# A change to a kernel

A Trainium2 kernel in raw Bass. Each change is traced through the code before it is run; then its result is given, and at the end why.

## The inputs

From the reference program:

~~~python
kernel_name = 'mk_decoder_postln_d2_seqx_r8_98fb0b'
~~~

The reference program's inputs, by name, type and shape:

~~~text
x: float32 [8, 128, 512]
ctx_4096: float32 [8, 128, 512]
mask_1x1xSxS2_ff0: float32 [1, 1, 128, 128]
L0_attn_w_down: float32 [128, 512]
L0_attn_b_down: float32 [128]
L0_attn_w_up: float32 [512, 128]
L0_attn_b_up: float32 [512]
L0_attn_gate1: float32 []
L0_attn_hy_in_w: float32 [552, 128]
L0_attn_hy_conv_w: float32 [288, 1, 7]
L0_attn_hy_conv_b: float32 [288]
L0_attn_hy_dt_bias: float32 [4]
L0_attn_hy_A_log: float32 [4]
L0_attn_hy_D: float32 [4]
L0_attn_hy_fcD_w: float32 [4, 256]
L0_attn_hy_norm_w: float32 [256]
L0_attn_hy_out_w: float32 [128, 256]
L0_xattn_Wq: float32 [1536, 512]
L0_xattn_Wk: float32 [384, 512]
L0_xattn_Wv: float32 [384, 512]
L0_xattn_Wo: float32 [512, 1536]
L0_ffn_gate_w: int32 [512, 1792]
L0_ffn_gate_z: int32 [4, 1792]
L0_ffn_gate_s: float32 [4, 1792]
L0_ffn_up_w: int32 [512, 1792]
L0_ffn_up_z: int32 [4, 1792]
L0_ffn_up_s: float32 [4, 1792]
L0_ffn_down_w: int32 [1792, 512]
L0_ffn_down_z: int32 [14, 512]
L0_ffn_down_s: float32 [14, 512]
L1_attn_w_qkv: float32 [1536, 512]
L1_attn_b_qkv: float32 [1536]
L1_attn_w_out: float32 [512, 512]
L1_attn_b_out: float32 [512]
L1_xattn_Wq: float32 [4096, 512]
L1_xattn_Wk: float32 [1024, 512]
L1_xattn_Wv: float32 [1024, 512]
L1_xattn_Wo: float32 [512, 4096]
L1_xattn_q_norm_w: float32 [128]
L1_xattn_k_norm_w: float32 [128]
L1_ffn_W: float32 [512, 512]
L1_ffn_b: float32 [512]
L1_ffn_A: float32 [8, 16, 512]
L1_ffn_B: float32 [8, 512, 16]
L1_ffn_router_W: float32 [8, 512]
L1_ffn_router_b: float32 [8]
~~~

## The kernel

This version passes the check below. Parts that the changes do not touch are left out, as marked.

~~~python
import math
from contextlib import ExitStack
import numpy as np
import concourse.bass as bass
from concourse import mybir
from concourse.alu_op_type import AluOpType as ALU
FP32 = mybir.dt.float32
F32R = mybir.dt.float32r
INT32 = mybir.dt.int32
ACT = mybir.ActivationFunctionType
AX = mybir.AxisListType.X
P = 128
B, S, D = 8, 128, 512
KC = D // P
TOK = B * S
HALF = 512
LN_EPS = 1e-5
def bc(ap, axis, shape):
    return ap.unsqueeze(axis).to_broadcast(shape)
def raw(ap):
    return ap.bitcast(FP32)
class Memory:
    def __init__(self, sb):
        self.xtok = sb("xtok", [P, B, D])
        self.xT_hi = sb("xT_hi", [P, KC, TOK], F32R)
        self.xT_lo = sb("xT_lo", [P, KC, TOK], F32R)
        self.cT_hi = sb("cT_hi", [P, KC, TOK], F32R)
        self.cT_lo = sb("cT_lo", [P, KC, TOK], F32R)
        self.ident, self.ones = sb("ident", [P, P]), sb("ones", [P, P])
        self.minus_half = sb("minus_half", [P, 32])
        self.stats, self.meanvar = sb("stats", [P, B, 6]), sb("meanvar", [P, B, 2])
        self.var, self.rstd = sb("var", [P, B]), sb("rstd", [P, B])
        self.norm_bank = None
# ... lines 34 to 42 left out
def three(pe, out, a_hi, a_lo, b_hi, b_lo, first, last):
    pe.matmul(out, a_hi, b_hi, start=first, stop=False)
    pe.matmul(out, a_lo, b_hi, start=False, stop=False)
    return pe.matmul(out, a_hi, b_lo, start=False, stop=last)
# ... lines 47 to 49 left out
def norm_vector(dve, m, s, transposed=True):
# ... lines 51 to 56 left out
    dve.tensor_scalar(m.var[:, :], m.meanvar[:, :, 1], LN_EPS, None, ALU.add).then_inc(s["var"], 1)
# ... lines 58 to 67 left out
def norm_gpsimd(pool, m, s):
    pool.wait_ge(s["var"], 1)
    pool.tensor_tensor(m.rstd[:, :], m.var[:, :], m.minus_half[:, 0:B], ALU.pow).then_inc(s["rstd"], 1)
def norm_tensor(pe, m, s):
    for b in range(B):
        pe.wait_ge(s["x"], b + 1)
        if b >= 2:
            pe.wait_ge(s["lo"], b - 1)
        for c in range(KC):
            last = pe.transpose(m.norm_bank[b % 2][:, c * P:(c + 1) * P], m.xtok[:, b, c * P:(c + 1) * P], m.ident[:, :])
        last.then_inc(s["turned"], 1)
def norm_scalar(act, m, s):
    for b in range(B):
        act.wait_ge(s["turned"], b + 1)
        act.activation(m.xT_hi[:, :, b * P:(b + 1) * P], m.norm_bank[b % 2][:, :].rearrange("p (c n) -> p c n", c=KC),
                       ACT.Copy).then_inc(s["hi"], 1)
DM, DIN, DST, NH, HDIM, TAPS = 128, 256, 16, 4, 64, 7
# ... lines 85 to 93 left out
        def sb(name, shape, dt=FP32):
            return ctx.enter_context(nc.sbuf_tensor("hy_" + name, shape, dt))
        def pb(name, n=HALF):
            return ctx.enter_context(nc.psum_tensor("hy_" + name, [P, n], FP32))
# ... lines 98 to 122 left out
        sp = [sb(f"sp{i}", [P, L * 2 * NH]) for i in range(6)]
# ... lines 124 to 137 left out
        bank = [pb(f"bank{i}") for i in range(6)]
        skip_bank = pb("skip_bank", L * NH)
        m.norm_bank = bank[2:4]
# ... lines 141 to 392 left out
class Attention:
    Q = 4
# ... lines 395 to 397 left out
        self.KEYS = key_tiles * P
# ... lines 399 to 403 left out
        self.LAG = 2
# ... lines 405 to 407 left out
def attention_stage(nc, m, io, sem, a):
    wq, wk, wv, wo = (io[w] for w in a.weights)
    G, HD, KT, T, KEYS, NQ, PARTS, U, CH, LAG, Q = a.G, a.HD, a.KT, a.T, a.KEYS, a.NH, a.PARTS, a.U, a.CH, a.LAG, a.Q
    KCH, QS = a.KCH, a.QS
    KW = 2 * HD if a.normed else HD
    scale = 1.0 / math.sqrt(HD)
    with ExitStack() as ctx:
        def sb(name, shape, dt=FP32):
            return ctx.enter_context(nc.sbuf_tensor(f"{a.tag}_{name}", shape, dt))
        def pb(name):
            return ctx.enter_context(nc.psum_tensor(f"{a.tag}_{name}", [P, HALF], FP32))
        raw_w = sb("raw_w", [P, Q * D])
        raw_q, raw_o = raw_w[:, 0:KC * Q * HD].rearrange("p (c n) -> p c n", c=KC), raw_w[0:HD, :].rearrange("p (h n) -> p h n", h=Q)
        q_hi, q_lo = (sb(n, [P, KC, Q * HD], F32R) for n in ("q_hi", "q_lo"))
        raw_kv, kv_hi, kv_lo = (sb(n, [P, KC, KW], dt) for n, dt in (("raw_kv", FP32), ("kv_hi", F32R), ("kv_lo", F32R)))
        o_hi, o_lo = (sb(n, [HD, Q, D], F32R) for n in ("o_hi", "o_lo"))
        qT = sb("qT", [HD, Q, TOK])
        if a.normed:
            kv = sb("kv", [P, T, 2 * HD])
# ... lines 427 to 430 left out
        kT = sb("kT", [HD, T, P])
        prob = sb("prob", [P, 3, NQ, KEYS])
        prT = sb("prT", [P, 2, NQ * KT, P])
        peak = sb("peak", [P, 3, NQ])
        total = sb("total", [P, 3, NQ])
        inv = sb("inv", [P, 3, NQ])
# ... lines 437 to 447 left out
        score = [pb(f"score{i}") for i in range(2)]
        turn = pb("turn")
        mixed = [pb(f"mixed{i}") for i in range(2)]
        rows = pb("rows")
        proj = [pb(f"proj{i}") for i in range(2)]
        m.norm_bank = proj
# ... lines 454 to 461 left out
        with nc.Block() as block:
# ... lines 463 to 468 left out
                def load(g):
                    sp.wait_ge(s["split_kv"], chunks * g)
                    for n, w in ((0, wk), (1, wv))[0:KW // HD]:
                        sp.dma_start(raw_kv[:, :, n * HD:(n + 1) * HD],
                                     w.rearrange("(c p) n -> p c n", p=P)[:, :, bass.ds(g * HD, HD)]).then_inc(s["ld_kv"], 16)
                    sp.wait_ge(s["split_o"], chunks * g)
                    sp.dma_start(raw_q[:, :, :], wq.rearrange("(c p) n -> p c n", p=P)[:, :, bass.ds(g * Q * HD, Q * HD)]).then_inc(s["ld_q"], 16)
                    sp.wait_ge(s["split_q"], chunks * (g + 1))
                    sp.dma_start(raw_o[:, :, :], wo.rearrange("(g h d) n -> g d h n", h=Q, d=HD)[bass.ds(g, 1), :, :, :]
                                 .rearrange("a d h n -> (a d) h n")).then_inc(s["ld_o"], 16)
# ... lines 479 to 486 left out
                def split(w, hi, lo, n, done, turn, high=s["split_hi"]):
                    one = bc(m.ones[0:w.shape[0], 0:1], 2, [w.shape[0], 1, w.shape[2]])
                    pool.tensor_tensor(hi[:, n:n + 1, :], w[:, n:n + 1, :], one, ALU.mult).then_inc(high, 1)
                    pool.wait_ge(high, turn + 1)
                    pool.tensor_tensor(lo[:, n:n + 1, :], w[:, n:n + 1, :], raw(hi[:, n:n + 1, :]), ALU.subtract).then_inc(done, 1)
# ... lines 492 to 569 left out
                    def scores(u):
                        b, h0 = u // PARTS, (u % PARTS) * NQ
                        if u >= 2:
                            pe.wait_ge(s["masked"] if a.normed else s["exp"], U * g + u - 1)
                        for h in range(NQ):
                            last = pe.matmul(score[u % 2][:, h * KEYS:(h + 1) * KEYS], qT[:, h0 + h, b * P:(b + 1) * P],
                                             kT[:, b * KT:(b + 1) * KT, :].rearrange("p t n -> p (t n)"), start=True, stop=True)
                        last.then_inc(s["score"], 1)
# ... lines 578 to 614 left out
                    def out_rows(b):
                        pe.wait_ge(s["out_lo"], U * g + PARTS * (b + 1))
                        pe.wait_ge(s["add"], B * g + b)
                        for h in range(Q):
                            last = three(pe, rows[:, :], out_hi[:, b % 2, h, :], out_lo[:, b % 2, h, :], o_hi[:, h, :], o_lo[:, h, :],
                                         h == 0, h == Q - 1)
                        last.then_inc(s["rows"], 1)
# ... lines 622 to 665 left out
            def _(act):
                def group(g):
# ... lines 668 to 683 left out
                    for j in range(2 * Q):
# ... lines 685 to 687 left out
                        if a.normed and j in a.TURN:
                            i = a.TURN.index(j)
                            act.wait_ge(s["k_turn"], 2 * g + i + 1)
                            act.activation(kT[:, 4 * i:4 * i + 4, :].rearrange("p t n -> p (t n)"), turn[0:HD, :], ACT.Copy,
                                           scale=nw2[:, :]).then_inc(s["kT"], 1)
# ... lines 693 to 716 left out
            def _(dve):
                def peaks(g, u):
                    b = u // PARTS
                    dve.wait_ge(s["score"], U * g + u + 1)
                    if a.normed:
# ... lines 722 to 729 left out
                        src = prob[:, u % 3, :, :]
                    else:
                        src = score[u % 2][:, :].rearrange("p (h n) -> p h n", h=NQ)
                    dve.tensor_reduce(peak[:, u % 3, :], src, AX, ALU.max, negate=True).then_inc(s["peak"], 1)
# ... lines 734 to 780 left out
                    dve.tensor_tensor(m.xtok[:, b, :], m.xtok[:, b, :], rows[:, :], ALU.add).then_inc(s["add"], 1)
# ... lines 782 to 789 left out
def context_stage(nc, m, io, sem):
    with ExitStack() as ctx:
        cT = ctx.enter_context(nc.sbuf_tensor("cT", [P, KC, TOK], FP32))
        ld, hi, lo = sem("c_ld"), sem("c_hi"), sem("c_lo")
# ... lines 794 to 809 left out
MT = 2
TURNS = INNER // (MT * P)
WIDE = MT * P
def ffn0_stage(nc, m, io, sem):
    with ExitStack() as ctx:
        def sb(name, shape, dt=FP32):
            return ctx.enter_context(nc.sbuf_tensor("ff_" + name, shape, dt))
        def pb(name):
            return ctx.enter_context(nc.psum_tensor("ff_" + name, [P, HALF], FP32))
# ... lines 819 to 829 left out
        rows = [pb(f"rows{i}") for i in range(2)]
        m.norm_bank = gate
# ... lines 832 to 836 left out
        with nc.Block() as block:
            @block.sync
            def _(sp):
                def load(g):
                    sp.wait_ge(s["sub_gu"], g)
                    sp.wait_ge(s["w_gu"], g)
                    cols = bass.ds(g * WIDE, WIDE)
# ... lines 844 to 858 left out
            def _(pool):
                def scale(g):
# ... lines 861 to 864 left out
                def low(g):
# ... lines 866 to 876 left out
            def _(pe):
                def group(g):
                    pe.wait_ge(s["lo_gu"], g + 1)
                    for j in range(CHAINS):
                        half, k = j // MT, j % MT
                        cols = slice(half * HALF, (half + 1) * HALF)
# ... lines 883 to 901 left out
            def _(act):
                def group(g):
                    for j in range(CHAINS + 1):
# ... lines 905 to 907 left out
                        if j:
                            n = j - 1
                            half, k = n // MT, n % MT
# ... lines 911 to 918 left out
            def _(dve):
                def subtract(g):
                    dve.wait_ge(s["ld_gu"], 96 * (g + 1))
                    dve.wait_ge(s["lo_gu"], g)
                    dve.tensor_tensor(gu_w[:, :, :, :], gu_q[:, :, :, :], gu_z[:, :, :, :], ALU.subtract).then_inc(s["sub_gu"], 1)
                    dve.wait_ge(s["ld_dn"], 48 * (g + 1))
                    dve.wait_ge(s["lo_dn"], g)
                    dve.tensor_tensor(dn_w[:, :, :], dn_q[:, :, :], dn_z[:, :, :], ALU.subtract).then_inc(s["sub_dn"], 1)
# ... lines 927 to 930 left out
                def high_dn(g):
                    dve.wait_ge(s["w_dn"], g + 1)
                    dve.wait_ge(s["rows"], B * g)
                    dve.tensor_copy(dn_hi[:, :, :], dn_w[:, :, :]).then_inc(s["hi_dn"], 1)
                def group(g, last):
                    for j in range(CHAINS + 1):
# ... lines 937 to 941 left out
                        if j:
                            n = j - 1
                            half, k = n // MT, n % MT
                            dve.wait_ge(s["h_hi"], CHAINS * g + n + 1)
                            dve.tensor_tensor(h_lo[:, k, half * HALF:(half + 1) * HALF], h[:, n % 2, :],
                                              raw(h_hi[:, k, half * HALF:(half + 1) * HALF]), ALU.subtract).then_inc(s["h_lo"], 1)
                        if j == 1 and not last:
                            subtract(g + 1)
                    if not last:
                        high_gu(g + 1)
                    for b in range(B):
                        dve.wait_ge(s["rows"], B * g + b + 1)
                        dve.wait_ge(s["add"], B * g + b)
                        dve.tensor_tensor(m.xtok[:, b, :], m.xtok[:, b, :], rows[b % 2][:, :], ALU.add).then_inc(s["add"], 1)
                    if not last:
                        high_dn(g + 1)
                subtract(0)
                high_gu(0)
                high_dn(0)
                group(0, False)
                with dve.Fori(1, TURNS - 1) as g:
                    group(g, False)
                group(TURNS - 1, True)
                dve.wait_ge(s["add"], B * TURNS)
                norm_vector(dve, m, n2)
AH = 32
# ... lines 968 to 1195 stand in the diff
def lora_stage(nc, m, io, sem):
    with ExitStack() as ctx:
        def sb(name, shape, dt=FP32):
            return ctx.enter_context(nc.sbuf_tensor("lo_" + name, shape, dt))
        def pb(name):
            return ctx.enter_context(nc.psum_tensor("lo_" + name, [P, HALF], FP32))
        WA = D + P
        w_raw, w_hi, w_lo = (sb(n, [P, KC, WA], dt) for n, dt in (("w_raw", FP32), ("w_hi", F32R), ("w_lo", F32R)))
        b_raw, b_hi, b_lo = (sb(n, [P, D], dt) for n, dt in (("b_raw", FP32), ("b_hi", F32R), ("b_lo", F32R)))
        bias = sb("bias", [P, D])
        r_w = sb("r_w", [P, KC, E_])
        r_b = sb("r_b", [B, E_])
        q_hi, q_lo, q = (sb(n, [P, KC, B]) for n in ("q_hi", "q_lo", "q"))
        lg, pr, wide = sb("lg", [B, E_]), sb("pr", [B, E_]), sb("wide", [B, E_, R_])
        pk, tot, inv = (sb(n, [B, 1]) for n in ("pk", "tot", "inv"))
        route = sb("route", [P, B])
        t = sb("t", [P, B, S])
        t_hi, t_lo = (sb(n, [P, B, S], F32R) for n in ("t_hi", "t_lo"))
        low = [pb(f"low{i}") for i in range(2)]
        rows = [pb(f"rows{i}") for i in range(2)]
        small = pb("small")
        s = {n: sem("lo_" + n) for n in (
            "ld_w", "ld_s", "hi", "lo", "chain", "q", "logits", "lg", "exp", "wide", "route", "low", "t_hi",
            "t_lo", "res", "rows", "add", "stored")}
        n5 = norm_sems(sem, "n5")
        with nc.Block() as block:
            @block.sync
            def _(sp):
                sp.dma_start(r_w[:, :, :], io["r_wT"].rearrange("(c p) n -> p c n", p=P)).then_inc(s["ld_s"], 16)
                sp.dma_start(r_b[:, :], io["r_b"].partition_broadcast(B)).then_inc(s["ld_s"], 16)
                sp.dma_start(bias[:, :], io["f_b"].partition_broadcast(P)).then_inc(s["ld_s"], 16)
                sp.dma_start(w_raw[:, :, D:WA], io["f_aT"].rearrange("(c p) n -> p c n", p=P)).then_inc(s["ld_w"], 16)
                sp.dma_start(w_raw[:, :, 0:D], io["f_wT"].rearrange("(c p) n -> p c n", p=P)).then_inc(s["ld_w"], 16)
                sp.dma_start(b_raw[:, :], io["f_bT"]).then_inc(s["ld_w"], 16)
                for b in range(B):
                    sp.wait_ge(n5["x"], b + 1)
                    sp.dma_start(io["out"][b, :, :], m.xtok[:, b, :]).then_inc(s["stored"], 16)
                sp.wait_ge(s["stored"], 16 * B)
            @block.gpsimd
            def _(pool):
                pool.wait_ge(s["ld_w"], 48)
                pool.wait_ge(s["hi"], 2)
                pool.tensor_tensor(w_lo[:, :, :], w_raw[:, :, :], raw(w_hi[:, :, :]), ALU.subtract).then_inc(s["lo"], 1)
                pool.tensor_tensor(b_lo[:, :], b_raw[:, :], raw(b_hi[:, :]), ALU.subtract).then_inc(s["lo"], 1)
# ... lines 1240 to 1277 left out
                dve.tensor_copy(w_hi[:, :, :], w_raw[:, :, :]).then_inc(s["hi"], 1)
                dve.tensor_copy(b_hi[:, :], b_raw[:, :]).then_inc(s["hi"], 1)
# ... lines 1280 to 1296 left out
                dve.tensor_tensor(m.xtok[:, :, :], m.xtok[:, :, :], bc(bias[:, :], 1, [P, B, D]), ALU.add).then_inc(s["res"], 1)
# ... lines 1298 to 1300 left out
                    dve.tensor_tensor(m.xtok[:, b, :], m.xtok[:, b, :], rows[b % 2][:, :], ALU.add).then_inc(s["add"], 1)
# ... lines 1302 to 1306 left out
        def sb(name, shape, dt=FP32):
            return ctx.enter_context(nc.sbuf_tensor(name, shape, dt))
# ... lines 1309 to 1319 left out
    return np.repeat(np.eye(HC, dtype=np.float32), AD, axis=0)
def alibi_bias():
    slopes = np.float32(1.0) / np.power(np.float32(2.0), np.arange(1, AH + 1, dtype=np.float32) * np.float32(8 / AH))
    bias = slopes[:, None] * np.arange(1 - S, 1, dtype=np.float32)[None, :]
# ... lines 1324 to 1349 left out
    arrays, io = {}, {}
# ... lines 1351 to 1353 left out
        io[name] = tensor
# ... lines 1355 to 1358 left out
~~~

## The check

Each version is built for the chip and then run in the instruction-level simulator with its race detector on. The run must end, and the outputs must be finite and agree with the reference within bounds. A version can fail by a data race, a semaphore race, a deadlock, NaN or inf, wrong values, a read of memory that it has not written, or a refusal by the build. The simulator fills memory that was never written with NaN and refuses most reads of bytes that still belong to an earlier tile.

## Change 1, to the kernel above

~~~diff
--- before.py
+++ after.py
@@ -968,228 +968,353 @@
 AD = D // AH
 HC = P // AD
 AC = AH // HC
-AUG = AD + 1
+def batch_stats(dve, m, s, b):
+    dve.bn_stats(m.stats[:, b, :], m.xtok[:, b, :]).then_inc(s["stats"], 1)
+    dve.wait_ge(s["stats"], b + 1)
+    dve.bn_aggr(m.meanvar[:, b, :], m.stats[:, b, :]).then_inc(s["aggr"], 1)
+    dve.wait_ge(s["aggr"], b + 1)
+    dve.tensor_scalar(m.var[:, b:b + 1], m.meanvar[:, b, 1:2], LN_EPS, None, ALU.add).then_inc(s["var"], 1)
+def batch_rstd(pool, m, s, b):
+    pool.wait_ge(s["var"], b + 1)
+    pool.tensor_tensor(m.rstd[:, b:b + 1], m.var[:, b:b + 1], m.minus_half[:, 0:1], ALU.pow).then_inc(s["rstd"], 1)
+def batch_scale(dve, m, s, b):
+    dve.wait_ge(s["rstd"], b + 1)
+    dve.tensor_scalar(m.xtok[:, b, :], m.xtok[:, b, :], m.meanvar[:, b, 0:1], m.rstd[:, b:b + 1],
+                      ALU.subtract, ALU.mult).then_inc(s["x"], 1)
+def batch_turn(pe, m, s, b, bank):
+    pe.wait_ge(s["x"], b + 1)
+    for c in range(KC):
+        last = pe.transpose(bank[:, c * P:(c + 1) * P], m.xtok[:, b, c * P:(c + 1) * P], m.ident[:, :])
+    last.then_inc(s["turned"], 1)
+def batch_high(act, m, s, b, bank):
+    act.wait_ge(s["turned"], b + 1)
+    act.activation(m.xT_hi[:, :, b * P:(b + 1) * P], bank.rearrange("p (c n) -> p c n", c=KC), ACT.Copy).then_inc(s["hi"], 1)
+def batch_low(dve, m, s, b, bank):
+    dve.wait_ge(s["hi"], b + 1)
+    dve.tensor_tensor(m.xT_lo[:, :, b * P:(b + 1) * P], bank.rearrange("p (c n) -> p c n", c=KC),
+                      raw(m.xT_hi[:, :, b * P:(b + 1) * P]), ALU.subtract).then_inc(s["lo"], 1)
 def self_stage(nc, m, io, sem):
+    UNITS = B * AC
+    PAIR = 2 * P
+    ROW = 32
+    PADDED = AH * ROW
+    STEPS = 4 * (B - 1) + 11
+    SMALL = 3 * AC + 2
     with ExitStack() as ctx:
         def sb(name, shape, dt=FP32):
             return ctx.enter_context(nc.sbuf_tensor("sa_" + name, shape, dt))
         def pb(name, n=HALF):
             return ctx.enter_context(nc.psum_tensor("sa_" + name, [P, n], FP32))
-        w_raw, w_hi, w_lo = (sb(n, [P, KC, 2 * P], dt) for n, dt in (("w_raw", FP32), ("w_hi", F32R), ("w_lo", F32R)))
-        o_raw, o_hi, o_lo = (sb(n, [P, KC, D], dt) for n, dt in (("o_raw", FP32), ("o_hi", F32R), ("o_lo", F32R)))
-        bias_qk = sb("bias_qk", [P, 2])
-        bias_v = sb("bias_v", [P, D])
+        w_hi, w_lo = m.cT_hi, m.cT_lo
+        wv_hi, wv_lo, wo_hi, wo_lo = (sb(n, [P, KC, D], F32R) for n in ("wv_hi", "wv_lo", "wo_hi", "wo_lo"))
+        work = sb("work", [P, 3 * KC * D])
+        raw_q, raw_k, raw_v = (work[:, n * KC * D:(n + 1) * KC * D].rearrange("p (c n) -> p c n", c=KC) for n in range(3))
+        prob = work[:, 0:3 * HC * S].rearrange("p (a h n) -> p a h n", a=3, h=HC)
+        prT = work[:, 3 * HC * S:5 * HC * S].rearrange("p (a h n) -> p a h n", a=2, h=HC)
+        KEYS = AC * 2 * PAIR
+        kv = sb("kv", [P, 2, KEYS + 2 * PADDED])
+        k_own = kv[:, :, 0:KEYS].rearrange("p a (c n s) -> p a c n s", c=AC, n=2)
+        v_pad = kv[:, :, KEYS:KEYS + 2 * PADDED].rearrange("p a (i x) -> p a i x", i=2)
+        raw_o = kv[:, 1, 0:KC * D].rearrange("p (c n) -> p c n", c=KC)
+        raw_c = kv[:, 0, :].rearrange("p (c n) -> p c n", c=KC)
+        qT = sb("qT", [P, 2, AC, PAIR])
+        alibi = sb("alibi", [P, AC, HC, S])
+        oT_hi, oT_lo = (sb(n, [P, 2, AC, P], F32R) for n in ("oT_hi", "oT_lo"))
+        own, par = sb("own", [P, HC]), sb("par", [P, 2])
+        bias = sb("bias", [P, 3, AC])
+        kb = sb("kb", [P, AC, 2])
         bias_o = sb("bias_o", [P, D])
-        own = sb("own", [P, HC])
-        alibi = sb("alibi", [P, HC, S])
-        qT, kT = sb("qT", [P, TOK]), sb("kT", [P, TOK])
-        k_own = sb("k_own", [P, 2, HC, S])
-        v = sb("v", [P, B, AH, AUG])
-        prob = sb("prob", [P, 3, HC, S])
-        prT = sb("prT", [P, HC, S])
-        peak = sb("peak", [P, 3, HC])
-        inv = sb("inv", [P, HC])
-        o_tok = sb("o_tok", [P, 2, HC, AD])
-        oT_hi, oT_lo = (sb(n, [P, KC, TOK], F32R) for n in ("oT_hi", "oT_lo"))
-        score = [pb(f"score{i}", HC * S) for i in range(2)]
+        peak, total, inv = (sb(n, [P, 3, HC]) for n in ("peak", "total", "inv"))
+        score = pb("score", 4 * HALF)
+        score4 = score[:, :].rearrange("p (j n) -> p j n", j=4)
         turn = pb("turn", HC * S)
-        pv = pb("pv")
-        back = pb("back")
-        proj = [turn[:, 0:HALF], turn[:, HALF:2 * HALF]]
-        m.norm_bank = proj
+        pv = pb("pv", P)
+        proj = pb("proj")
         s = {n: sem("sa_" + n) for n in (
-            "ld_w", "ld_qk", "ld_v", "ld_o", "ld_own", "ld_alibi", "split_hi", "split", "o_hi", "o_lo",
-            "ld_wv", "wv_hi", "wv_lo", "ones", "v_proj", "proj", "v", "qk", "k_own", "score", "masked", "peak", "exp", "turn", "prT", "pv", "inv",
-            "o_tok", "back", "oT_hi", "oT_lo", "res", "rows", "add")}
+            "ld_q", "ld_k", "ld_v", "ld_o", "ld_small", "ld_alibi", "ld_c", "q_hi", "q_lo", "k_hi", "k_lo", "v_hi", "v_lo",
+            "o_hi", "o_lo", "par", "kb", "zeros", "res", "proj", "q", "qk", "vt", "score", "masked", "peak", "exp_a", "sub",
+            "exp_b", "tot", "inv", "norm", "turn", "prT", "pv", "oT_hi", "oT_lo", "rows", "add", "c_hi", "c_lo")}
         n3 = norm_sems(sem, "n3")
-        LAG = 2
-        PROJ = 4
+        def pair_qk(pe, p, c, q_out, k_out):
+            cols = slice(p * PAIR, (p + 1) * PAIR)
+            for n, out in ((0, q_out), (1, k_out)):
+                if out is None:
+                    continue
+                for k in range(KC):
+                    f = slice(n * D + c * P, n * D + (c + 1) * P)
+                    last = three(pe, out, w_hi[:, k, f], w_lo[:, k, f], m.xT_hi[:, k, cols], m.xT_lo[:, k, cols], k == 0, k == KC - 1)
+            return last
+        def batch_v(pe, b, out):
+            for k in range(KC):
+                last = three(pe, out, m.xT_hi[:, k, b * P:(b + 1) * P], m.xT_lo[:, k, b * P:(b + 1) * P],
+                             wv_hi[:, k, :], wv_lo[:, k, :], k == 0, k == KC - 1)
+            return last
+        def evac_k(act, p, c, src):
+            for n in range(2):
+                last = act.activation(k_own[:, p % 2, c, n, :], src, ACT.Identity, bias=kb[:, c, n:n + 1], scale=par[:, n:n + 1])
+            last.then_inc(s["qk"], 1)
+        def evac_q(act, p, c, src):
+            return act.activation(qT[:, p % 2, c, :], src, ACT.Identity, bias=bias[:, 0, c:c + 1])
+        def evac_v(act, b, src):
+            heads = src.rearrange("p (a n d) -> p a n d", n=2, d=AD)
+            blocks = v_pad[:, b // 2 % 2, b % 2, :].rearrange("p (a x) -> p a x", x=2 * ROW)
+            act.activation(blocks[:, :, 0:AD], heads[:, :, 0, :], ACT.Copy)
+            act.activation(blocks[:, :, 2 * ROW - AD:2 * ROW], heads[:, :, 1, :], ACT.Copy).then_inc(s["vt"], 1)
         with nc.Block() as block:
             @block.sync
             def _(sp):
-                sp.dma_start(own[:, :], io["own"]).then_inc(s["ld_own"], 16)
-                sp.dma_start(o_raw[:, :, :], io["w_qkvT"].rearrange("(c p) n -> p c n", p=P)[:, :, 2 * D:3 * D]).then_inc(s["ld_wv"], 16)
-                sp.dma_start(bias_v[:, :], io["b_qkv"][2 * D:3 * D].partition_broadcast(P)).then_inc(s["ld_v"], 16)
-                sp.dma_start(bias_o[:, :], io["b_out"].partition_broadcast(P)).then_inc(s["ld_o"], 16)
-                def load(c):
-                    sp.wait_ge(s["split"], c)
-                    for n in range(2):
-                        sp.dma_start(w_raw[:, :, n * P:(n + 1) * P],
-                                     io["w_qkvT"].rearrange("(c p) n -> p c n", p=P)[:, :, bass.ds(c * P + n * D, P)]).then_inc(s["ld_w"], 16)
-                    sp.wait_ge(s["qk"], 4 * c)
-                    for n in range(2):
-                        sp.dma_start(bias_qk[:, n:n + 1], io["b_qkv"][bass.ds(c * P + n * D, P)].rearrange("(p a) -> p a", a=1)).then_inc(s["ld_qk"], 16)
-                    sp.wait_ge(s["masked"], B * c)
-                    sp.dma_start(alibi[:, :, :], io["alibi"].rearrange("(c h) q k -> c q h k", h=HC)[bass.ds(c, 1), :, :, :]
-                                 .rearrange("a q h k -> (a q) h k")).then_inc(s["ld_alibi"], 16)
-                load(0)
-                sp.wait_ge(s["wv_lo"], 1)
-                sp.dma_start(o_raw[:, :, :], io["w_oT"].rearrange("(c p) n -> p c n", p=P)).then_inc(s["ld_o"], 16)
-                with sp.Fori(1, AC) as c:
-                    load(c)
+                cols = io["w_qkvT"].rearrange("(c p) n -> p c n", p=P)
+                sp.dma_start(raw_q, cols[:, :, 0:D]).then_inc(s["ld_q"], 16)
+                sp.dma_start(raw_k, cols[:, :, D:2 * D]).then_inc(s["ld_k"], 16)
+                sp.dma_start(raw_v, cols[:, :, 2 * D:3 * D]).then_inc(s["ld_v"], 16)
+                for c in range(AC):
+                    sp.dma_start(alibi[:, c, :, :], io["alibi"].rearrange("(c h) q k -> c q h k", h=HC)[c, :, :, :]).then_inc(s["ld_alibi"], 16)
+                sp.dma_start(raw_o, io["w_oT"].rearrange("(c p) n -> p c n", p=P)).then_inc(s["ld_o"], 16)
+                ctxT = io["ctxT"].rearrange("(c p) n -> p c n", p=P)
+                sp.wait_ge(s["score"], UNITS - 2 * AC)
+                sp.dma_start(raw_c[:, 0:2, :], ctxT[:, 0:2, :]).then_inc(s["ld_c"], 16)
+                sp.wait_ge(s["pv"], UNITS - 2 * AC)
+                sp.dma_start(raw_c[:, 2:4, :], ctxT[:, 2:4, :]).then_inc(s["ld_c"], 16)
             @block.gpsimd
             def _(pool):
-                def split(c):
-                    pool.wait_ge(s["ld_w"], 32 * (c + 1))
-                    pool.wait_ge(s["proj"], PROJ * c)
-                    pool.tensor_tensor(w_hi[:, :, :], w_raw[:, :, :], bc(m.ones[:, 0:1], 2, [P, KC, 2 * P]), ALU.mult).then_inc(s["split_hi"], 1)
-                    pool.wait_ge(s["split_hi"], c + 1)
-                    pool.tensor_tensor(w_lo[:, :, :], w_raw[:, :, :], raw(w_hi[:, :, :]), ALU.subtract).then_inc(s["split"], 1)
-                def chunk(c, last):
-                    for b in range(B):
-                        if b == 0:
-                            pool.wait_ge(s["qk"], 4 * c + 2)
-                        pool.wait_ge(s["score"], B * c + max(b - 1, 0))
-                        pool.tensor_tensor(k_own[:, b % 2, :, :], bc(kT[:, b * P:(b + 1) * P], 1, [P, HC, S]),
-                                           bc(own[:, :], 2, [P, HC, S]), ALU.mult).then_inc(s["k_own"], 1)
-                        if b == 3 and not last:
-                            split(c + 1)
-                pool.memset(v[:, :, :, :], 1.0).then_inc(s["ones"], 1)
-                split(0)
-                pool.wait_ge(s["ld_own"], 16)
-                chunk(0, False)
-                with pool.Fori(1, AC - 1) as c:
-                    chunk(c, False)
-                chunk(AC - 1, True)
-                norm_gpsimd(pool, m, n3)
+                zeros = kv[:, :, KEYS:KEYS + 2 * PADDED].rearrange("p a (y x) -> p a y x", x=2 * ROW)
+                for a in range(2):
+                    pool.memset(zeros[:, a, :, AD:2 * ROW - AD], 0.0).then_inc(s["zeros"], 1)
+                pool.wait_ge(s["k_hi"], 1)
+                pool.tensor_tensor(w_lo[:, :, D:2 * D], raw_k, raw(w_hi[:, :, D:2 * D]), ALU.subtract).then_inc(s["k_lo"], 1)
+                pool.wait_ge(s["o_hi"], 1)
+                pool.tensor_tensor(wo_lo[:, :, :], raw_o, raw(wo_hi[:, :, :]), ALU.subtract).then_inc(s["o_lo"], 1)
+                pool.wait_ge(s["ld_small"], 16 * SMALL)
+                for b in range(B):
+                    pool.tensor_tensor(m.xtok[:, b, :], m.xtok[:, b, :], bias_o[:, :], ALU.add).then_inc(s["res"], 1)
+                for t in range(STEPS):
+                    if t >= 9 and (t - 9) % 4 == 0:
+                        batch_rstd(pool, m, n3, (t - 9) // 4)
+                    u = t - 1
+                    if 0 <= u < UNITS:
+                        pool.wait_ge(s["inv"], u + 1)
+                        pool.tensor_tensor(prob[:, u % 3, :, :], prob[:, u % 3, :, :], bc(inv[:, u % 3, :], 2, [P, HC, S]), ALU.mult).then_inc(s["norm"], 1)
+                    if t < UNITS:
+                        half = prob[:, t % 3, HC // 2:HC, :]
+                        pool.wait_ge(s["peak"], t + 1)
+                        pool.tensor_tensor(half, half, bc(peak[:, t % 3, HC // 2:HC], 2, [P, HC // 2, S]), ALU.add).then_inc(s["sub"], 1)
+                    if UNITS - 4 <= t < UNITS:
+                        k = t - (UNITS - 4)
+                        pool.wait_ge(s["c_hi"], k + 1)
+                        pool.tensor_tensor(m.cT_lo[:, k, :], raw_c[:, k, :], raw(m.cT_hi[:, k, :]), ALU.subtract).then_inc(s["c_lo"], 1)
             @block.tensor
             def _(pe):
-                def chunk(c):
-                    pe.wait_ge(s["split"], c + 1)
-                    for j in range(PROJ):
-                        if j >= 2:
-                            pe.wait_ge(s["qk"], 4 * c + j - 1)
-                        n, half = 1 - j // 2, j % 2
-                        cols = slice(half * HALF, (half + 1) * HALF)
-                        for k in range(KC):
-                            last = three(pe, proj[j % 2], w_hi[:, k, n * P:(n + 1) * P], w_lo[:, k, n * P:(n + 1) * P],
-                                         m.xT_hi[:, k, cols], m.xT_lo[:, k, cols], k == 0, k == KC - 1)
-                        last.then_inc(s["proj"], 1)
-                    for b in range(B + LAG + 1):
-                        u = b - LAG
-                        if 0 <= u < B:
-                            pe.wait_ge(s["exp"], B * c + u + 1)
-                            for n in range(HC):
-                                last = pe.transpose(turn[:, n * P:(n + 1) * P], prob[:, u % 3, n, :], m.ident[:, :])
-                            last.then_inc(s["turn"], 1)
-                        if b < B:
-                            pe.wait_ge(s["k_own"], B * c + b + 1)
-                            if b == 0:
-                                pe.wait_ge(s["qk"], 4 * (c + 1))
-                            if b >= 2:
-                                pe.wait_ge(s["masked"], B * c + b - 1)
-                            for n in range(2):
-                                last = pe.matmul(score[b % 2][:, n * HALF:(n + 1) * HALF], qT[:, b * P:(b + 1) * P],
-                                                 k_own[:, b % 2, :, :].rearrange("p h n -> p (h n)")[:, n * HALF:(n + 1) * HALF],
-                                                 start=True, stop=True)
-                            last.then_inc(s["score"], 1)
-                        if u >= 1:
-                            pe.wait_ge(s["o_tok"], B * c + u)
-                            pe.wait_ge(s["oT_lo"], B * c + u - 1)
-                            pe.transpose(back[:, 0:P], o_tok[:, (u - 1) % 2, :, :].rearrange("p h d -> p (h d)"), m.ident[:, :]).then_inc(s["back"], 1)
-                        if 0 <= u < B:
-                            pe.wait_ge(s["prT"], B * c + u + 1)
-                            for n in range(HC):
-                                last = pe.matmul(pv[:, n * AUG:(n + 1) * AUG], prT[:, n, :], v[:, u, bass.ds(c * HC + n, 1), :].rearrange("p a d -> p (a d)"),
-                                                 start=True, stop=True)
-                            last.then_inc(s["pv"], 1)
-                pe.wait_ge(s["wv_lo"], 1)
-                for t in range(B):
-                    if t >= 2:
-                        pe.wait_ge(s["v"], t - 1)
-                    for k in range(KC):
-                        last = three(pe, proj[t % 2], m.xT_hi[:, k, t * P:(t + 1) * P], m.xT_lo[:, k, t * P:(t + 1) * P],
-                                     o_hi[:, k, :], o_lo[:, k, :], k == 0, k == KC - 1)
-                    last.then_inc(s["v_proj"], 1)
-                pe.wait_ge(s["v"], B)
-                chunk(0)
-                with pe.Fori(1, AC) as c:
-                    chunk(c)
-                pe.wait_ge(s["oT_lo"], AC * B)
-                pe.wait_ge(s["o_lo"], 1)
-                for b in range(B):
-                    if b >= 2:
-                        pe.wait_ge(s["add"], b - 1)
-                    for k in range(KC):
-                        last = three(pe, score[b % 2][:, 0:HALF], oT_hi[:, k, b * P:(b + 1) * P], oT_lo[:, k, b * P:(b + 1) * P],
-                                     o_hi[:, k, :], o_lo[:, k, :], k == 0, k == KC - 1)
+                def scores(u):
+                    b, c = u // AC, u % AC
+                    p, i = b // 2, b % 2
+                    pe.wait_ge(s["qk"], 4 * p + c + 1)
+                    if u:
+                        pe.wait_ge(s["masked"], u)
+                    for j in range(4):
+                        rows = slice(ROW * j, ROW * (j + 1))
+                        last = pe.matmul(score4[:, j, 0:PAIR].rearrange("p (n k) -> p n k", n=2),
+                                         qT[rows, p % 2, c, i * P:(i + 1) * P],
+                                         k_own[rows, p % 2, c, :, i * P:(i + 1) * P], start=True, stop=True)
+                    last.then_inc(s["score"], 1)
+                def turned(u):
+                    pe.wait_ge(s["norm"], u + 1)
+                    if u:
+                        pe.wait_ge(s["prT"], u)
+                    for h in range(HC):
+                        last = pe.transpose(turn[:, h * P:(h + 1) * P], prob[:, u % 3, h, :], m.ident[:, :])
+                    last.then_inc(s["turn"], 1)
+                def values(u):
+                    b, c = u // AC, u % AC
+                    pe.wait_ge(s["prT"], u + 1)
+                    pe.wait_ge(s["vt"], b + 1)
+                    if u:
+                        pe.wait_ge(s["oT_lo"], u)
+                    for n in range(2):
+                        for j in range(4):
+                            h = c * HC + 2 * j + n
+                            last = pe.matmul(pv[ROW * j:ROW * (j + 1), :],
+                                             v_pad[:, b // 2 % 2, b % 2, h * ROW:(h + 1) * ROW],
+                                             prT[:, u % 2, 2 * j + n, :], start=n == 0, stop=n == 1)
+                    last.then_inc(s["pv"], 1)
+                def out_rows(b):
+                    pe.wait_ge(s["oT_lo"], AC * (b + 1))
+                    pe.wait_ge(s["o_lo"], 1)
+                    for c in range(AC):
+                        last = three(pe, proj[:, :], oT_hi[:, b % 2, c, :], oT_lo[:, b % 2, c, :], wo_hi[:, c, :], wo_lo[:, c, :],
+                                     c == 0, c == AC - 1)
                     last.then_inc(s["rows"], 1)
-                norm_tensor(pe, m, n3)
+                pe.wait_ge(s["q_lo"], 1)
+                for c in range(AC):
+                    pair_qk(pe, 0, c, score4[:, c, 0:PAIR], None).then_inc(s["proj"], 1)
+                pe.wait_ge(s["k_lo"], 1)
+                for c in range(AC):
+                    pe.wait_ge(s["q"], c + 1)
+                    pair_qk(pe, 0, c, None, score4[:, c, 0:PAIR]).then_inc(s["proj"], 1)
+                pe.wait_ge(s["v_lo"], 1)
+                for i in range(2):
+                    batch_v(pe, i, turn[:, i * HALF:(i + 1) * HALF]).then_inc(s["proj"], 1)
+                pe.wait_ge(s["qk"], AC)
+                pe.wait_ge(s["zeros"], 2)
+                for t in range(STEPS):
+                    k, p = t % 8, t // 8 + 1
+                    fill = p < B // 2
+                    if t < UNITS:
+                        scores(t)
+                    if 0 <= t - 2 < UNITS:
+                        if t == 2:
+                            pe.wait_ge(s["vt"], 2)
+                        turned(t - 2)
+                    if t >= 10 and k in (2, 6):
+                        if fill:
+                            pe.wait_ge(s["qk"], 4 * p + (2 if k == 2 else 4))
+                        batch_turn(pe, m, n3, (t - 10) // 4, proj[:, :])
+                    if 0 <= t - 3 < UNITS:
+                        values(t - 3)
+                    if fill and k in (0, 1, 4, 5):
+                        c = {0: 0, 1: 1, 4: 2, 5: 3}[k]
+                        if k == 0 and t >= 8 or k == 4 and t >= 8:
+                            pe.wait_ge(s["add"], (t - 8) // 4 + 1)
+                        elif k == 4:
+                            pe.wait_ge(s["vt"], 2 * p + 1)
+                        elif k in (1, 5):
+                            pe.wait_ge(s["qk"], 4 * p + c)
+                        pair_qk(pe, p, c, proj[:, 0:PAIR], proj[:, PAIR:HALF]).then_inc(s["proj"], 1)
+                    if fill and k in (2, 6):
+                        if t >= 10:
+                            pe.wait_ge(n3["lo"], (t - 10) // 4 + 1)
+                        else:
+                            pe.wait_ge(s["qk"], 4 * p + (2 if k == 2 else 4))
+                        batch_v(pe, 2 * p + (k == 6), proj[:, :]).then_inc(s["proj"], 1)
+                    if t >= 7 and k in (3, 7) and (t - 7) // 4 < B:
+                        if fill:
+                            pe.wait_ge(s["vt"], 2 * p + (1 if k == 3 else 2))
+                        elif t >= 11:
+                            pe.wait_ge(n3["lo"], (t - 11) // 4 + 1)
+                        out_rows((t - 7) // 4)
             @block.scalar
             def _(act):
-                def chunk(c):
-                    act.wait_ge(s["ld_qk"], 32 * (c + 1))
-                    act.wait_ge(s["score"], B * c)
-                    act.wait_ge(s["k_own"], B * c)
-                    for j in range(4):
-                        n, half = 1 - j // 2, j % 2
-                        act.wait_ge(s["proj"], PROJ * c + j + 1)
-                        act.activation((kT if n else qT)[:, half * HALF:(half + 1) * HALF], proj[j % 2], ACT.Identity,
-                                       bias=bias_qk[:, n:n + 1]).then_inc(s["qk"], 1)
-                    for b in range(B + LAG):
-                        u = b - LAG
-                        if u >= 0:
-                            act.wait_ge(s["turn"], B * c + u + 1)
-                            act.wait_ge(s["pv"], B * c + u)
-                            act.activation(prT[:, :, :].rearrange("p h n -> p (h n)"), turn[:, :], ACT.Copy).then_inc(s["prT"], 1)
-                        if b < B:
-                            act.wait_ge(s["peak"], B * c + b + 1)
-                            for n in range(HC):
-                                last = act.activation(prob[:, b % 3, n, :], prob[:, b % 3, n, :], ACT.Exp, bias=peak[:, b % 3, n:n + 1])
-                            last.then_inc(s["exp"], 1)
-                chunk(0)
-                with act.Fori(1, AC) as c:
-                    chunk(c)
-                norm_scalar(act, m, n3)
+                act.dma_start(own[:, :], io["own"]).then_inc(s["ld_small"], 16)
+                for n in range(3):
+                    for c in range(AC):
+                        f = n * D + c * P
+                        act.dma_start(bias[:, n, c:c + 1], io["b_qkv"][f:f + P].rearrange("(p a) -> p a", a=1)).then_inc(s["ld_small"], 16)
+                act.dma_start(bias_o[:, :], io["b_out"].partition_broadcast(P)).then_inc(s["ld_small"], 16)
+                act.wait_ge(s["ld_k"], 16)
+                act.activation(w_hi[:, :, D:2 * D], raw_k, ACT.Copy).then_inc(s["k_hi"], 1)
+                act.wait_ge(s["ld_small"], 16 * SMALL)
+                act.wait_ge(s["kb"], 1)
+                for c in range(AC):
+                    act.wait_ge(s["proj"], c + 1)
+                    evac_q(act, 0, c, score4[:, c, 0:PAIR]).then_inc(s["q"], 1)
+                for c in range(AC):
+                    act.wait_ge(s["proj"], AC + c + 1)
+                    evac_k(act, 0, c, score4[:, c, 0:PAIR])
+                act.wait_ge(s["ld_o"], 16)
+                act.activation(wo_hi[:, :, :], raw_o, ACT.Copy).then_inc(s["o_hi"], 1)
+                for i in range(2):
+                    act.wait_ge(s["proj"], 2 * AC + i + 1)
+                    evac_v(act, i, turn[:, i * HALF:(i + 1) * HALF])
+                def evac(t):
+                    k, p = t % 8, t // 8 + 1
+                    n = 6 * (p - 1) + (k if k < 3 else k - 1) + 2 * AC + 2
+                    if p >= B // 2:
+                        return
+                    if k in (0, 1, 4, 5):
+                        c = {0: 0, 1: 1, 4: 2, 5: 3}[k]
+                        act.wait_ge(s["proj"], n + 1)
+                        if t == 0:
+                            act.wait_ge(s["o_lo"], 1)
+                        if p >= 2:
+                            act.wait_ge(s["score"], 8 * (p - 1))
+                        evac_q(act, p, c, proj[:, 0:PAIR])
+                        evac_k(act, p, c, proj[:, PAIR:HALF])
+                    elif k in (2, 6):
+                        act.wait_ge(s["proj"], n + 1)
+                        if p >= 2:
+                            act.wait_ge(s["pv"], 8 * (p - 2) + 4 * (1 + (k == 6)))
+                        evac_v(act, 2 * p + (k == 6), proj[:, :])
+                for t in range(STEPS):
+                    if t:
+                        evac(t - 1)
+                    u = t - 2
+                    if 0 <= u < UNITS:
+                        act.wait_ge(s["turn"], u + 1)
+                        if u >= 2:
+                            act.wait_ge(s["pv"], u - 1)
+                        act.activation(prT[:, u % 2, :, :].rearrange("p h n -> p (h n)"), turn[:, :], ACT.Copy).then_inc(s["prT"], 1)
+                    if t >= 10 and (t - 10) % 4 == 0:
+                        batch_high(act, m, n3, (t - 10) // 4, proj[:, :])
+                    u = t - 3
+                    if 0 <= u < UNITS:
+                        b, c = u // AC, u % AC
+                        act.wait_ge(s["pv"], u + 1)
+                        if b >= 2:
+                            act.wait_ge(s["rows"], b - 1)
+                        act.activation(oT_hi[:, b % 2, c, :], pv[:, :], ACT.Identity,
+                                       bias=bias[:, 2, c:c + 1]).then_inc(s["oT_hi"], 1)
+                    if t < UNITS:
+                        act.wait_ge(s["peak"], t + 1)
+                        for h in range(HC // 2):
+                            last = act.activation(prob[:, t % 3, h, :], prob[:, t % 3, h, :], ACT.Exp, bias=peak[:, t % 3, h:h + 1],
+                                                  accum_out=total[:, t % 3, h:h + 1])
+                        last.then_inc(s["exp_a"], 1)
+                        act.wait_ge(s["sub"], t + 1)
+                        act.activation(prob[:, t % 3, HC // 2:HC, :], prob[:, t % 3, HC // 2:HC, :], ACT.Exp).then_inc(s["exp_b"], 1)
             @block.vector
             def _(dve):
-                dve.wait_ge(s["ld_wv"], 16)
-                dve.tensor_copy(o_hi[:, :, :], o_raw[:, :, :]).then_inc(s["wv_hi"], 1)
-                dve.wait_ge(s["wv_hi"], 1)
-                dve.tensor_tensor(o_lo[:, :, :], o_raw[:, :, :], raw(o_hi[:, :, :]), ALU.subtract).then_inc(s["wv_lo"], 1)
-                dve.wait_ge(s["ones"], 1)
+                dve.wait_ge(s["ld_q"], 16)
+                dve.tensor_copy(w_hi[:, :, 0:D], raw_q).then_inc(s["q_hi"], 1)
+                dve.wait_ge(s["q_hi"], 1)
+                dve.tensor_tensor(w_lo[:, :, 0:D], raw_q, raw(w_hi[:, :, 0:D]), ALU.subtract).then_inc(s["q_lo"], 1)
+                dve.wait_ge(s["ld_small"], 16 * SMALL)
+                dve.tensor_reduce(par[:, :], own[:, :].rearrange("p (a n) -> p n a", n=2), AX, ALU.add).then_inc(s["par"], 1)
+                dve.wait_ge(s["par"], 1)
+                dve.tensor_tensor(kb[:, :, :], bc(bias[:, 1, :], 2, [P, AC, 2]), bc(par[:, :], 1, [P, AC, 2]), ALU.mult).then_inc(s["kb"], 1)
                 dve.wait_ge(s["ld_v"], 16)
-                for t in range(B):
-                    dve.wait_ge(s["v_proj"], t + 1)
-                    dve.tensor_tensor(v[:, t, :, 0:AD], proj[t % 2].rearrange("p (h d) -> p h d", h=AH),
-                                      bias_v[:, :].rearrange("p (h d) -> p h d", h=AH), ALU.add).then_inc(s["v"], 1)
-                dve.wait_ge(s["ld_o"], 32)
-                dve.tensor_copy(o_hi[:, :, :], o_raw[:, :, :]).then_inc(s["o_hi"], 1)
-                dve.wait_ge(s["o_hi"], 1)
-                dve.tensor_tensor(o_lo[:, :, :], o_raw[:, :, :], raw(o_hi[:, :, :]), ALU.subtract).then_inc(s["o_lo"], 1)
-                dve.tensor_tensor(m.xtok[:, :, :], m.xtok[:, :, :], bc(bias_o[:, :], 1, [P, B, D]), ALU.add).then_inc(s["res"], 1)
-                def chunk(c):
-                    dve.wait_ge(s["ld_alibi"], 16 * (c + 1))
-                    for b in range(B + LAG + 1):
-                        if b < B:
-                            dve.wait_ge(s["score"], B * c + b + 1)
-                            dve.scalar_tensor_tensor(prob[:, b % 3, :, :], score[b % 2][:, :].rearrange("p (h n) -> p h n", h=HC),
-                                                     1.0 / math.sqrt(AD), alibi[:, :, :], ALU.mult, ALU.add).then_inc(s["masked"], 1)
-                            dve.wait_ge(s["masked"], B * c + b + 1)
-                            dve.tensor_reduce(peak[:, b % 3, :], prob[:, b % 3, :, :], AX, ALU.max, negate=True).then_inc(s["peak"], 1)
-                        u = b - LAG
-                        if u >= 1:
-                            dve.wait_ge(s["back"], B * c + u)
-                            cols = oT_hi[:, bass.ds(c, 1), (u - 1) * P:u * P].rearrange("p a n -> p (a n)")
-                            low = oT_lo[:, bass.ds(c, 1), (u - 1) * P:u * P].rearrange("p a n -> p (a n)")
-                            dve.tensor_scalar(cols, back[:, 0:P], 1.0, None, ALU.mult).then_inc(s["oT_hi"], 1)
-                            dve.wait_ge(s["oT_hi"], B * c + u)
-                            dve.tensor_tensor(low, back[:, 0:P], raw(cols), ALU.subtract).then_inc(s["oT_lo"], 1)
-                        if 0 <= u < B:
-                            got = pv[:, 0:HC * AUG].rearrange("p (h d) -> p h d", h=HC)
-                            dve.wait_ge(s["pv"], B * c + u + 1)
-                            dve.reciprocal(inv[:, :], got[:, :, AD]).then_inc(s["inv"], 1)
-                            dve.wait_ge(s["inv"], B * c + u + 1)
-                            dve.tensor_tensor(o_tok[:, u % 2, :, :], got[:, :, 0:AD], bc(inv[:, :], 2, [P, HC, AD]), ALU.mult).then_inc(s["o_tok"], 1)
-                chunk(0)
-                with dve.Fori(1, AC) as c:
-                    chunk(c)
-                dve.wait_ge(s["res"], 1)
-                for b in range(B):
-                    dve.wait_ge(s["rows"], b + 1)
-                    dve.tensor_tensor(m.xtok[:, b, :], m.xtok[:, b, :], score[b % 2][:, 0:HALF], ALU.add).then_inc(s["add"], 1)
-                dve.wait_ge(s["add"], B)
-                norm_vector(dve, m, n3)
+                dve.tensor_copy(wv_hi[:, :, :], raw_v).then_inc(s["v_hi"], 1)
+                dve.wait_ge(s["v_hi"], 1)
+                dve.tensor_tensor(wv_lo[:, :, :], raw_v, raw(wv_hi[:, :, :]), ALU.subtract).then_inc(s["v_lo"], 1)
+                dve.wait_ge(s["ld_alibi"], 16 * AC)
+                dve.wait_ge(s["res"], B)
+                for t in range(STEPS):
+                    u = t - 1
+                    if 0 <= u < UNITS:
+                        dve.wait_ge(s["exp_b"], u + 1)
+                        dve.tensor_reduce(total[:, u % 3, HC // 2:HC], prob[:, u % 3, HC // 2:HC, :], AX, ALU.add).then_inc(s["tot"], 1)
+                        dve.wait_ge(s["exp_a"], u + 1)
+                        dve.wait_ge(s["tot"], u + 1)
+                        dve.reciprocal(inv[:, u % 3, :], total[:, u % 3, :]).then_inc(s["inv"], 1)
+                    if t < UNITS:
+                        dve.wait_ge(s["score"], t + 1)
+                        if t >= 3:
+                            dve.wait_ge(s["turn"], t - 2)
+                        c = t % AC
+                        dve.scalar_tensor_tensor(prob[:, t % 3, :, :].rearrange("p (j n) k -> p j (n k)", n=2), score4[:, :, 0:PAIR],
+                                                 1.0 / math.sqrt(AD), alibi[:, c, :, :].rearrange("p (j n) k -> p j (n k)", n=2),
+                                                 ALU.mult, ALU.add).then_inc(s["masked"], 1)
+                        dve.wait_ge(s["masked"], t + 1)
+                        dve.tensor_reduce(peak[:, t % 3, :], prob[:, t % 3, :, :], AX, ALU.max, negate=True).then_inc(s["peak"], 1)
+                    if t >= 8 and (t - 8) % 4 == 0 and (t - 8) // 4 < B:
+                        b = (t - 8) // 4
+                        dve.wait_ge(s["rows"], b + 1)
+                        dve.tensor_tensor(m.xtok[:, b, :], m.xtok[:, b, :], proj[:, :], ALU.add).then_inc(s["add"], 1)
+                        dve.wait_ge(s["add"], b + 1)
+                        batch_stats(dve, m, n3, b)
+                    if t >= 9 and (t - 9) % 4 == 0:
+                        batch_scale(dve, m, n3, (t - 9) // 4)
+                    if t >= 10 and (t - 10) % 4 == 0:
+                        batch_low(dve, m, n3, (t - 10) // 4, proj[:, :])
+                    u = t - 3
+                    if 0 <= u < UNITS:
+                        b, c = u // AC, u % AC
+                        dve.wait_ge(s["oT_hi"], u + 1)
+                        dve.scalar_tensor_tensor(oT_lo[:, b % 2, c, :], pv[:, :], bias[:, 2, c:c + 1],
+                                                 raw(oT_hi[:, b % 2, c, :]), ALU.add, ALU.subtract).then_inc(s["oT_lo"], 1)
+                    if UNITS - 4 <= t < UNITS:
+                        k = t - (UNITS - 4)
+                        dve.wait_ge(s["ld_c"], 32)
+                        dve.tensor_copy(m.cT_hi[:, k, :], raw_c[:, k, :]).then_inc(s["c_hi"], 1)
+                dve.wait_ge(s["c_lo"], KC)
 E_, R_ = 8, 16
 SCALING = 2.0
 Q_FIRST, Q_END = 107, S - 1
~~~

### Trace

1. Hunks in order.
 - `AUG` goes; six `batch_*` helpers arrive, doing add-to-norm work per batch on n3 semaphores.
 - Allocation: `w_hi/w_lo` alias `m.cT_hi/lo`; `work` aliases raw_q/k/v with prob and prT; `kv` aliases k_own, v_pad, raw_o, raw_c; PSUM score (4 banks), turn (2), pv (512 bytes), proj.
 - Queues: sync loads; pool residual, subtract, normalise; PE unrolled over STEPS; ACT evacuations and exps; DVE mask, sums, adds, norms; a ctxT split at the end.

2. Constants: AD=16, HC=8, AC=4, UNITS=32, PAIR=256, PADDED=1024, STEPS=39, SMALL=14. The ld_small DMAs number 1+12+1=14, so 224 matches. Per-partition SBUF of the stage: wv/wo 32768, work 24576, kv 32768, qT 8192, alibi 16384, oT 8192, small about 2.4 KB; 125336 in all. The old list sums above 129024 (oT 32768, o 24576, v 17408, w 12288, prob 12288 and so on). Space shrinks, so it fits.

3. PSUM: 4+2 banks, then pv, then proj; at most 8 banks. Does proj start on a bank after the 512-byte pv? If not, `proj[:, PAIR:HALF]` would cross a bank. Placement by the allocator is not printed; this remains a residual risk and no finding. Semaphores rise from 34 to 41 names; the kernel total cannot be formed.

4. Algebra. `par[p,n]` is 1 when (p//16)%2==n. `evac_k` yields par*k + par*bias, a key masked to one head of each 32-row pair. `scores` uses 32 rows at 32j, writes columns (n k) of bank j; head 2j+n. DVE reads `score4[:, :, 0:PAIR]` as (j, n k), matching alibi. The four row tiles write four different banks, which the Trainium skill's PSUM page requires. v_pad blocks of 64: data 0:16 and 48:64, zeros 16:48 by memset (AD:2*ROW-AD). Head 2j fills rows 0..15, head 2j+1 rows 16..31 of `pv[32j:32j+32]`. With n outer, each quadrant gets start at n=0 and accumulates at n=1; that page's zero region is bank by quadrant, so tiles do not clear each other. The v bias is added after normalised weights, which sum to 1. Correct.

5. Aliases at the start. raw_q spans floats 0..2047 of work, raw_k 2048..4095, raw_v 4096..6143; prob 0..3071, prT 3072..5119. Does DVE overwrite raw_k while pool reads it? The first prob write waits `score` 1, and PE waited q_lo, k_lo, v_lo before it; k_lo follows k_hi. prT waits `turn`, later still. raw_o lies in k_own slot 1; the p=1 evacuation at t=0 waits o_lo 1, and o_lo waits o_hi. Closed.

6. Prologue cycles. PE needs q_lo, k_lo, v_lo. ACT gives k_hi before kb; DVE gives kb after q_lo; pool gives k_lo, then waits o_hi, which ACT gives after `evac_k`, and then res. DVE makes v_lo before waiting res. K into bank c waits `q` c+1, so PE and ACT never share a bank. No cycle.

7. First loop trips. t=0: scores(0), masked 1, peak 1, pool sub 1, ACT exp_b 1; PE also puts pair 1, c=0 in proj. t=1: scores(1) waits masked 1; PE waits qk 5, given by evac(0). t=2: turned(0) waits norm 1 (pool t=1, inv 1 from DVE t=1) and vt 2; batch_v waits qk 6 from evac(1), before ACT's prT(0). t=3: values(0) waits prT 1; ACT oT_hi(0) waits pv 1; DVE oT_lo(0) comes after its peak(3). t=4: values(1) waits oT_lo 1; pair c=2 waits vt 3 from evac(2). No engine waits on a later item of its own chain.

8. Ring slots. prob t%3 is rewritten after `turn` t-2, that is, unit t-3 transposed. Its ACT, pool and DVE users precede that. prT u%2 waits pv u-1. peak, total and inv hang on the same `turn` chain. pv: DVE waits oT_hi, so ACT and DVE reads do not meet; PE waits oT_lo u. turn waits prT u. oT b%2 waits rows b-1, so out_rows(b-2) finished. k_own/qT for p=2 wait score 8, p=3 score 16; v_pad waits pv 4 and 8, then 12 and 16. Closed.

9. The proj bank, the busiest place. t=7 out_rows(0) waits vt 4. t=8 waits add 1, reached by DVE t=8 after rows 1. t=9 waits qk 9. t=10: batch_turn(0) waits qk 10 and x 1; x comes from DVE t=9 through pool rstd at t=9, var from DVE t=8. ACT batch_high waits turned, DVE batch_low waits hi, PE batch_v waits lo 1. In between PE issues values(7), needing oT_lo 7 from DVE t=9. t=11 waits vt 5; t=12 add 2; t=13 qk 11; t=14 qk 12; t=15 vt 6. `proj` targets: 10 in the prologue, 6 per pair; k=4 of p=1 gives n=13, wait 14, matching the fourteenth increment.

10. Tail. t=24: no fill. t=26 batch_turn(4) has no qk wait; x 5 implies add 5, so the old rows are read. t=27 out_rows(5) waits lo 5; t=35 out_rows(7) waits lo 7 and oT_lo 32 (unit 31 at DVE t=34). t=36 add 8, t=37 rstd/scale, t=38 the last turn, high and low; STEPS=39 covers it. At t=38, (38-10)//4=7.

11. Does batch_high overwrite xT still needed? Batch b is turned at t=10+4b; pair p is projected by t=8(p-1)+6. Batches 0, 1 belong to pair 0; batch 2 at t=18 follows pair 1's t=6. ACT waits `turned`, which follows those matmuls in PE order, and the Trainium skill's TensorE page says matmuls complete in program order.

12. ctxT: raw_c[0:2] covers k_own slot 0, loaded after score 24, so units 16..23 (pair 2, its last user) are done. raw_c[2:4] covers v_pad slot 0, after pv 24. The first DVE copy, at t=28, waits ld_c 32 and follows score 29, past the last projection from w_hi at t=21. Pool's c_lo waits c_hi at the end of its t=28, after its norm(27) and sub(28), so DVE is not starved. The call order of `context_stage` is left out; either order leaves m.cT holding the split context.

13. Names: `norm_sems` is left out, so "stats" and "aggr" are not seen. DVE reads meanvar after aggr and rstd after its wait; pool's bias add to xtok finishes before the DVE loop through res 8. ACT's bias and par reads follow ld_small and kb. Closed.

14. No fault follows from printed lines. The riskiest access is the proj reuse at t=10, closed by `pe.wait_ge(n3["lo"], (t - 10) // 4 + 1)`. Residual risk is bank placement after pv and the unseen semaphore total. The forecast is a pass.

Verdict before the run: it passes the check (chance of passing: 76 in 100).

### Result

The version passed the check. It also gave the right result on a Trainium2 chip.

## Why change 1 passed

A near version failed with a data race:

~~~text
PsumBankConflict: PSUM bank conflict (core 0): Activation READ(sa_score) and the earlier PE WRITE(sa_score) both use PSUM bank 0, partitions 0-31, and nothing orders them: the earlier instruction is PE instruction #3162 and engine Activation is only synchronized with PE instructions through #3114.
Prior Instruction I-4594 :  PE Matmult out=[dt.float32@sa_score_set+256:[[2048, 128], [1, 256]]] in=[dt.float32r@xT_lo_set+3072:[[4096, 128], [1, 256]], dt.float32r@cT_hi_set+3584:[[4096, 128], [1, 128]]] start_tensor_calc=False stop_tensor_calc=True tile_size=(128, 128) tile_position=(0, 0)  update:S[sa_proj]++1
[cut]
~~~

From that version to this one (the hunks that bear on the fault; 6 others are left out):

~~~diff
--- before.py
+++ after.py
@@ -1147,8 +1146,9 @@
                 pe.wait_ge(s["q_lo"], 1)
                 for c in range(AC):
-                    pair_qk(pe, 0, c, score[:, c * HALF:c * HALF + PAIR], None).then_inc(s["proj"], 1)
+                    pair_qk(pe, 0, c, score4[:, c, 0:PAIR], None).then_inc(s["proj"], 1)
                 pe.wait_ge(s["k_lo"], 1)
                 for c in range(AC):
-                    pair_qk(pe, 0, c, None, score[:, c * HALF + PAIR:(c + 1) * HALF]).then_inc(s["proj"], 1)
+                    pe.wait_ge(s["q"], c + 1)
+                    pair_qk(pe, 0, c, None, score4[:, c, 0:PAIR]).then_inc(s["proj"], 1)
                 pe.wait_ge(s["v_lo"], 1)
                 for i in range(2):
@@ -1206,8 +1206,8 @@
                 for c in range(AC):
                     act.wait_ge(s["proj"], c + 1)
-                    evac_q(act, 0, c, score[:, c * HALF:c * HALF + PAIR])
+                    evac_q(act, 0, c, score4[:, c, 0:PAIR]).then_inc(s["q"], 1)
                 for c in range(AC):
                     act.wait_ge(s["proj"], AC + c + 1)
-                    evac_k(act, 0, c, score[:, c * HALF + PAIR:(c + 1) * HALF])
+                    evac_k(act, 0, c, score4[:, c, 0:PAIR])
                 act.wait_ge(s["ld_o"], 16)
                 act.activation(wo_hi[:, :, :], raw_o, ACT.Copy).then_inc(s["o_hi"], 1)
~~~

The place most easily broken is the four `score` banks, which hold first the pair-0 q and k projections and then every unit's scores.

The near version put q in columns 0–255 and k in columns 256–511 of one bank. PE could then write k into bank 0 while ACT still read q there: disjoint bytes, one bank. Its message names a PE write at `sa_score_set+256` with `xT_lo` and `cT_hi` (the aliased `w_hi`), a k projection, against an ACT read of `sa_score`, bank 0, partitions 0-31; the read is `evac_q` for c=0, since `evac_k` for c=0 waits for the `proj` increment of that very write.

This version makes ACT increment `q`, and PE runs `pe.wait_ge(s["q"], c + 1)` before the k chain of bank c. In the loop of this version `pe.wait_ge(s["masked"], u)` orders DVE's read of unit u-1 before PE's write of unit u to the same banks. `pv` holds one unit at a time, guarded by `pe.wait_ge(s["oT_lo"], u)`. The near version's lines at these two places are not printed, and its message does not concern them.

The deciding rule is in the PSUM page of the Trainium skill and in the message: two engines must be ordered per bank and quadrant, not per address.

The trace in hindsight. Step 6 decided it: "K into bank c waits `q` c+1, so PE and ACT never share a bank"; the loop's `masked` wait was named in step 7 only for t=1, and step 8 covered pv and turn.

Step 9's waits recount right: "t=9 waits qk 9" is k=1, p=2, c=1, so 4·2+1=9, and "t=15 vt 6" is k=7, p=2, so 2·2+2=6. Step 2's "old list sums above 129024" holds: the items it names alone make 32768+24576+17408+12288+12288=99328, and the alibi, k_own, qT, kT, prT and bias_o add 4096+8192+4096+4096+4096+2048, giving 125952 before bias_v's 2048 and smaller tiles.

The pass settles step 3's doubt on bank placement and the semaphore total. Steps 3, 12 and 13 rested partly on left-out lines.

To carry over. When a change packs several results into one PSUM bank, check that every engine's read of the bank is ordered before the next PE write to it, by bank and quadrant, even where the columns are disjoint.
